# Layer 3 in two column halves, with its transposes, ReLU and layer 4 moved into the same tile, and the pair transposes and last split banks rearranged

A Trainium2 kernel in raw Bass, reviewed for correctness before it was run.

## The reference

~~~python
import numpy as np
import jax
import jax.numpy as jnp
def _softmax(x, axis=-1):
    return jax.nn.softmax(x, axis=axis)
def _gelu(x):
    return jax.nn.gelu(x, approximate=True)
def _silu(x):
    return jax.nn.silu(x)
def _sigmoid(x):
    return jax.nn.sigmoid(x)
def _layernorm(x, axis=-1, eps=1e-05):
    m = jnp.mean(x, axis=axis, keepdims=True)
    v = jnp.var(x, axis=axis, keepdims=True)
    return (x - m) / jnp.sqrt(v + eps)
def _scatter_add(tgt, idx, src, axis=0):
    return tgt.at[idx].add(src)
def _segment_sum(src, seg, n):
    return jax.ops.segment_sum(src, seg, n)
kernel_name = 'mk_rec_standalone_d1_rec_r8_6c65bb'
def setup_inputs(seed: int=0):
    np.random.seed(seed)
    _w = jnp.asarray
    def _rec_inputs():
        import jax
        import jax.numpy as jnp
        _rk = jax.random.key(seed)
        r_dense_x = -0.00338568 + 1.0005 * jax.random.normal(jax.random.fold_in(_rk, 1), (512, 13), jnp.float32)
        r_cat_idx = jnp.stack([jax.random.randint(jax.random.fold_in(jax.random.fold_in(_rk, 2), 0), (512,), 2, 12500, jnp.int32), jax.random.randint(jax.random.fold_in(jax.random.fold_in(_rk, 2), 1), (512,), 1, 99999, jnp.int32), jax.random.randint(jax.random.fold_in(jax.random.fold_in(_rk, 2), 2), (512,), 0, 12500, jnp.int32), jax.random.randint(jax.random.fold_in(jax.random.fold_in(_rk, 2), 3), (512,), 5, 12500, jnp.int32), jax.random.randint(jax.random.fold_in(jax.random.fold_in(_rk, 2), 4), (512,), 20, 99993, jnp.int32), jax.random.randint(jax.random.fold_in(jax.random.fold_in(_rk, 2), 5), (512,), 0, 99993, jnp.int32), jax.random.randint(jax.random.fold_in(jax.random.fold_in(_rk, 2), 6), (512,), 2, 99999, jnp.int32), jax.random.randint(jax.random.fold_in(jax.random.fold_in(_rk, 2), 7), (512,), 2, 99995, jnp.int32), jax.random.randint(jax.random.fold_in(jax.random.fold_in(_rk, 2), 8), (512,), 0, 99999, jnp.int32), jax.random.randint(jax.random.fold_in(jax.random.fold_in(_rk, 2), 9), (512,), 2, 99986, jnp.int32), jax.random.randint(jax.random.fold_in(jax.random.fold_in(_rk, 2), 10), (512,), 4, 99999, jnp.int32), jax.random.randint(jax.random.fold_in(jax.random.fold_in(_rk, 2), 11), (512,), 15, 99999, jnp.int32), jax.random.randint(jax.random.fold_in(jax.random.fold_in(_rk, 2), 12), (512,), 0, 99989, jnp.int32), jax.random.randint(jax.random.fold_in(jax.random.fold_in(_rk, 2), 13), (512,), 5, 99990, jnp.int32), jax.random.randint(jax.random.fold_in(jax.random.fold_in(_rk, 2), 14), (512,), 2, 99996, jnp.int32), jax.random.randint(jax.random.fold_in(jax.random.fold_in(_rk, 2), 15), (512,), 3, 99994, jnp.int32), jax.random.randint(jax.random.fold_in(jax.random.fold_in(_rk, 2), 16), (512,), 0, 99998, jnp.int32), jax.random.randint(jax.random.fold_in(jax.random.fold_in(_rk, 2), 17), (512,), 13, 99998, jnp.int32), jax.random.randint(jax.random.fold_in(jax.random.fold_in(_rk, 2), 18), (512,), 10, 12498, jnp.int32), jax.random.randint(jax.random.fold_in(jax.random.fold_in(_rk, 2), 19), (512,), 0, 99999, jnp.int32), jax.random.randint(jax.random.fold_in(jax.random.fold_in(_rk, 2), 20), (512,), 0, 99995, jnp.int32), jax.random.randint(jax.random.fold_in(jax.random.fold_in(_rk, 2), 21), (512,), 1, 99998, jnp.int32), jax.random.randint(jax.random.fold_in(jax.random.fold_in(_rk, 2), 22), (512,), 1, 99997, jnp.int32), jax.random.randint(jax.random.fold_in(jax.random.fold_in(_rk, 2), 23), (512,), 2, 99989, jnp.int32), jax.random.randint(jax.random.fold_in(jax.random.fold_in(_rk, 2), 24), (512,), 6, 12500, jnp.int32), jax.random.randint(jax.random.fold_in(jax.random.fold_in(_rk, 2), 25), (512,), 2, 99995, jnp.int32)], axis=1)
        return (r_dense_x, r_cat_idx)
    r_dense_x, r_cat_idx = _rec_inputs()
    def _L0_rec_setup():
        import jax, jax.numpy as jnp
        import numpy as np
        N_CAT, N_CONT, E, VOCAB = (26, 13, 128, 12500)
        B = 2048
        DENSE_DIMS = [512, 256]
        TOP_DIMS = [1024, 1024, 512, 256]
        N_PAIRS = (N_CAT + 1) * N_CAT // 2
        TOP_IN = N_PAIRS + E
        def _dense_params(key, dims):
            Ws, bs, ks = ([], [], jax.random.split(key, len(dims) - 1))
            for i, k in enumerate(ks):
                fan_in, fan_out = (dims[i], dims[i + 1])
                Ws.append(jax.random.normal(k, (fan_in, fan_out), jnp.float32) / np.sqrt(fan_in).astype(np.float32))
                bs.append(jnp.zeros((fan_out,), jnp.float32))
            return (Ws, bs)
        key = jax.random.key(seed)
        k_x, k_i, k_e, k_b, k_t = jax.random.split(key, 5)
        dense_x = jax.random.normal(k_x, (B, N_CONT), jnp.float32)
        cat_idx = jax.random.randint(k_i, (B, N_CAT), 0, VOCAB, jnp.int64)
        emb_table = jax.random.normal(k_e, (N_CAT, VOCAB, E), jnp.float32) * 0.01
        (Wd1, Wd2, Wdf), (bd1, bd2, bdf) = _dense_params(k_b, [N_CONT] + DENSE_DIMS + [E])
        (Wt1, Wt2, Wt3, Wt4, Wo), (bt1, bt2, bt3, bt4, bo) = _dense_params(k_t, [TOP_IN] + TOP_DIMS + [1])
        return dict(dense_x=dense_x, cat_idx=cat_idx, emb_table=emb_table, Wd1=Wd1, bd1=bd1, Wd2=Wd2, bd2=bd2, Wdf=Wdf, bdf=bdf, Wt1=Wt1, bt1=bt1, Wt2=Wt2, bt2=bt2, Wt3=Wt3, bt3=bt3, Wt4=Wt4, bt4=bt4, Wo=Wo, bo=bo)
    _L0_rec_all = _L0_rec_setup()
    _L0_rec_in = {k: v for k, v in _L0_rec_all.items() if k in ('emb_table', 'Wd1', 'bd1', 'Wd2', 'bd2', 'Wdf', 'bdf', 'Wt1', 'bt1', 'Wt2', 'bt2', 'Wt3', 'bt3', 'Wt4', 'bt4', 'Wo', 'bo')}
    del _L0_rec_all
    return {'r_dense_x': r_dense_x, 'r_cat_idx': r_cat_idx, 'L0_rec_emb_table': _L0_rec_in['emb_table'], 'L0_rec_Wd1': _L0_rec_in['Wd1'], 'L0_rec_bd1': _L0_rec_in['bd1'], 'L0_rec_Wd2': _L0_rec_in['Wd2'], 'L0_rec_bd2': _L0_rec_in['bd2'], 'L0_rec_Wdf': _L0_rec_in['Wdf'], 'L0_rec_bdf': _L0_rec_in['bdf'], 'L0_rec_Wt1': _L0_rec_in['Wt1'], 'L0_rec_bt1': _L0_rec_in['bt1'], 'L0_rec_Wt2': _L0_rec_in['Wt2'], 'L0_rec_bt2': _L0_rec_in['bt2'], 'L0_rec_Wt3': _L0_rec_in['Wt3'], 'L0_rec_bt3': _L0_rec_in['bt3'], 'L0_rec_Wt4': _L0_rec_in['Wt4'], 'L0_rec_bt4': _L0_rec_in['bt4'], 'L0_rec_Wo': _L0_rec_in['Wo'], 'L0_rec_bo': _L0_rec_in['bo']}
def reference(r_dense_x, r_cat_idx, L0_rec_emb_table, L0_rec_Wd1, L0_rec_bd1, L0_rec_Wd2, L0_rec_bd2, L0_rec_Wdf, L0_rec_bdf, L0_rec_Wt1, L0_rec_bt1, L0_rec_Wt2, L0_rec_bt2, L0_rec_Wt3, L0_rec_bt3, L0_rec_Wt4, L0_rec_bt4, L0_rec_Wo, L0_rec_bo):
    import jax
    import jax.numpy as jnp
    def _L0_rec_ref(dense_x, cat_idx, emb_table, Wd1, bd1, Wd2, bd2, Wdf, bdf, Wt1, bt1, Wt2, bt2, Wt3, bt3, Wt4, bt4, Wo, bo):
        import jax, jax.numpy as jnp
        import numpy as np
        N_CAT, N_CONT, E, VOCAB = (26, 13, 128, 12500)
        B = 2048
        DENSE_DIMS = [512, 256]
        TOP_DIMS = [1024, 1024, 512, 256]
        N_PAIRS = (N_CAT + 1) * N_CAT // 2
        TOP_IN = N_PAIRS + E
        def _dense_params(key, dims):
            Ws, bs, ks = ([], [], jax.random.split(key, len(dims) - 1))
            for i, k in enumerate(ks):
                fan_in, fan_out = (dims[i], dims[i + 1])
                Ws.append(jax.random.normal(k, (fan_in, fan_out), jnp.float32) / np.sqrt(fan_in).astype(np.float32))
                bs.append(jnp.zeros((fan_out,), jnp.float32))
            return (Ws, bs)
        fm = emb_table[jnp.arange(N_CAT)[None, :], cat_idx]
        h = jax.nn.relu(dense_x @ Wd1 + bd1)
        h = jax.nn.relu(h @ Wd2 + bd2)
        dense = jax.nn.relu(h @ Wdf + bdf)
        Z = jnp.concatenate([fm, dense[:, None, :]], axis=1)
        S = jnp.einsum('bie,bje->bij', Z, Z)
        iu, ju = np.triu_indices(N_CAT + 1, k=1)
        interactions = S[:, iu, ju]
        x = jnp.concatenate([interactions, dense], axis=-1)
        x = jax.nn.relu(x @ Wt1 + bt1)
        x = jax.nn.relu(x @ Wt2 + bt2)
        x = jax.nn.relu(x @ Wt3 + bt3)
        x = jax.nn.relu(x @ Wt4 + bt4)
        return jax.nn.sigmoid(x @ Wo + bo)
    y = _L0_rec_ref(r_dense_x, r_cat_idx, L0_rec_emb_table, L0_rec_Wd1, L0_rec_bd1, L0_rec_Wd2, L0_rec_bd2, L0_rec_Wdf, L0_rec_bdf, L0_rec_Wt1, L0_rec_bt1, L0_rec_Wt2, L0_rec_bt2, L0_rec_Wt3, L0_rec_bt3, L0_rec_Wt4, L0_rec_bt4, L0_rec_Wo, L0_rec_bo)
    return y
_drawn_inputs = setup_inputs
def setup_inputs(seed=0):
    import zlib
    import numpy as np
    out = dict(_drawn_inputs(seed))
    spreads = {'L0_rec_bd1': (0.0, 0.8),
     'L0_rec_bd2': (0.0, 0.8),
     'L0_rec_bdf': (0.0, 0.8),
     'L0_rec_bt1': (0.0, 0.731),
     'L0_rec_bt2': (0.0, 0.285),
     'L0_rec_bt3': (0.0, 0.524),
     'L0_rec_bt4': (0.0, 0.8)}
    factors = {'r_dense_x': 4.758,
     'L0_rec_emb_table': 8.0,
     'L0_rec_Wd1': 5.207,
     'L0_rec_Wd2': 5.439,
     'L0_rec_Wdf': 3.865,
     'L0_rec_Wt1': 4.142,
     'L0_rec_Wt2': 2.74,
     'L0_rec_Wt3': 4.233,
     'L0_rec_Wt4': 3.12,
     'L0_rec_Wo': 4.006}
    for name, (base, spread) in spreads.items():
        noise = np.random.default_rng([zlib.crc32(name.encode()), seed]).standard_normal(out[name].shape)
        drawn = base * np.exp(spread * noise) if base else spread * noise
        out[name] = jnp.asarray(drawn.astype(out[name].dtype))
    for name, factor in factors.items():
        out[name] = (out[name] * factor).astype(out[name].dtype)
    return out
~~~

## The kernel before

This version passed the check below.

Parts that the change does not touch are left out, as marked.

~~~python
import concourse.bass as bass
from concourse import mybir
from contextlib import ExitStack
F32 = mybir.dt.float32
F32R = mybir.dt.float32r
I32 = mybir.dt.int32
U32 = mybir.dt.uint32
ALU = mybir.AluOpType
ACT = mybir.ActivationFunctionType
P = 128
N_CAT, N_CONT, E, VOCAB = 26, 13, 128, 12500
BATCH = 512
TILES = BATCH // P
BOT = [N_CONT, 512, 256, E]
NZ = N_CAT + 1
HALF = NZ // 2
PAIRS = NZ * HALF
PAIR_CHUNKS = 3
IC = NZ // PAIR_CHUNKS
PC = IC * HALF
TOP = [PAIRS + E, 1024, 1024, 512, 256]
M1, M2, M3 = (n // P for n in TOP[1:4])
HALF2 = TOP[2] // 2
Q = 4
GROUPS = P // Q
SQ = 32
SETS = 4
SET = P // SETS
BF = P // SET
SET_BLOCKS = 6
BLOCKS = N_CAT
SET_COLUMNS = TILES * SETS * SET_BLOCKS
GROUP_BLOCKS = [4, 3, 4, 2, 4, 3, 4, 1, 1]
NG = len(GROUP_BLOCKS)
GROUP_FROM = [sum(GROUP_BLOCKS[:g]) for g in range(NG)]
ACT_ZT, DVE_ZT = 8, 7
ACT_GROUPS = (0, 2, 4, 6)
RING = 34
PRODUCTS_1, PRODUCTS_2, PRODUCTS_3 = 6 * PAIR_CHUNKS, 6 * M1, 3 * M2
FEATURES_1 = [{6: [0]}] * 3 + [{}]
FEATURES_2 = [{3: [1], 18: [2], 28: [3], 46: [4]}] * 3 + [{}]
FEATURES_3 = [{1: [5], 7: [6], 9: [7], 12: [8]}] * 3 + [{}]
GRAMS_2 = [{10: 0, 34: 1}] * 3 + [{}]
GRAMS_3 = [{5: 2, 14: 3}] * 3 + [{}]
TURN_3_IN_1, LAYER_4_IN_1 = 3, 6
SUMS = 5
FIRST_CHUNKS = 2
FIRST_PAIRS = PRODUCTS_3 - 3
ACT_ROWS = IC
FIRST_COLUMNS = 2 * SET_BLOCKS
TURN_1, TURN_1B = PRODUCTS_1 - 5, 4
TURN_2 = PRODUCTS_2 // 2 + 6
TURN_2B = 4
TURNS = 5
LAST_TURN = 7
LOADS = [("w2", 0), ("w2", 1), ("w2", 2), ("w1", 0), ("w1", 1), ("w1", 2)] + [("w2", k) for k in range(3, M1)] + [("w3", k) for k in range(0, M2, 2)]
LOADS_12 = PAIR_CHUNKS + M1
WHOLE_SPLITS = LOADS_12 - 1
SPLITS = [(name, k, 0, TOP[1]) for name, k in LOADS[:WHOLE_SPLITS]]
SPLITS += [("w2", M1 - 1, h * 512, 512) for h in range(2)]
SPLITS += [("w3", k, 0, 512) for k in range(M2)]
SPLITS_1 = 1 + SPLITS.index(("w1", 2, 0, TOP[1]))
SPLITS_H0, SPLITS_H1 = WHOLE_SPLITS + 4, WHOLE_SPLITS + 8
def split_of_w2(k):
    return max(n for n, s in enumerate(SPLITS) if s[0:2] == ("w2", k))
COLS = {}
_at = 0
# ... lines 68 to 70 left out
N_SMALL = _at
ROW2, ROW3, ROW4, ROWO = 0, TOP[2], TOP[2] + TOP[3], TOP[2] + TOP[3] + TOP[4]
N_ROWS = ROWO + TOP[4]
ROW1 = N_ROWS
def block_column(t, i):
    u, i = divmod(BLOCKS * t + i, BLOCKS // 2)
    if i == SET_BLOCKS:
        return SET_COLUMNS + u
    return 2 * SET_BLOCKS * u + (i if i < SET_BLOCKS else i - 1)
def group_of(i):
    return max(g for g in range(NG) if GROUP_FROM[g] <= i)
# ... lines 82 to 84 left out
def build(nc, x_t, cat_idx, emb, small, rows_in, wd1, wd2, wdf, wt1, wt2, wt3, wt4, out):
    ctx = ExitStack()
    with ctx:
        def sb(name, shape, dt=F32, where=ctx):
            return where.enter_context(nc.sbuf_tensor(name, shape, dt))
        def pb(name, shape, dt=F32):
            return ctx.enter_context(nc.psum_tensor(name, shape, dt))
        def sem(name):
            return ctx.enter_context(nc.semaphore(name))
# ... lines 94 to 182 left out
        l2_ready = sem("l2_ready")
        a2_hi = sem("a2_hi")
        a2_lo = sem("a2_lo")
        l3_ready = sem("l3_ready")
        raw_ready = sem("raw_ready")
        turned = sem("turned")
        a3_ready = sem("a3_ready")
        a4_act = sem("a4_act")
        a4_dve = sem("a4_dve")
        l4_ready = sem("l4_ready")
        z4_ready = sem("z4_ready")
        logits_ready = sem("logits_ready")
        logits_turned = sem("logits_turned")
        probs_ready = sem("probs_ready")
        out_done = sem("out_done")
        def bias(name, m):
            return sm[:, COLS[name] + m:COLS[name] + m + 1]
        def sums_of(t, i):
            return mp[:, (SUMS * t + i) % 2, :]
        def last_turned(k0, k1):
            return tp[:, 1, 0:P] if k0 == 2 else tp[:, 0, (k0 % 3) * P:(k0 % 3 + k1 - k0) * P]
        def pairs_by_chunk(c0, c1):
            return gp[0:PC, 1 + c0:1 + c1, 0:P]
        def grams_by_column(i0, i1):
            return gp[:, 0:2, :].rearrange("p k (g j) -> p j (k g)", j=SQ)[:, i0:i1, :]
        def pairs_of(i0, n):
            flat = xb[:].rearrange("p a b -> p (a b)")
            return bass.AP(tensor=flat.tensor, offset=flat.offset + (SQ + 1) * i0 + SQ, ap=[list(flat.ap[0]), [SQ + 1, n], [SQ, HALF]])
        def zt_features(j, f0, f1):
            return zt[:].rearrange("p g q f -> p (g q) f")[:, SET * (j % 2):SET * (j % 2 + 1), f0:f1]
        def transposed(g, n0, nf):
            return gp[:, 2 + g % 2, n0 * SET:(n0 + nf) * SET].rearrange("p (f r) -> p r f", f=nf)
        def split_weights(n):
            name, k, c, size = SPLITS[n]
            if name == "w1":
                return [w[0:PC, k, :] for w in (w1, w1l)]
            if name == "w2":
                return [w[:, k, c:c + size] for w in (w2, w2l)]
            return [w[:, k, :] for w in (w3, w3l)]
        def split_bank(n):
            if n >= WHOLE_SPLITS:
                return mp[:, 0 if SPLITS_H0 <= n < SPLITS_H1 else 1, :]
            rows_of = PC if SPLITS[n][0] == "w1" else P
            return tp[:].rearrange("p k n -> p (k n)")[0:rows_of, :]
        block = ctx.enter_context(nc.Block())
        @block.sync
        def _(sp):
            sp.dma_start(idx[:], cat_idx).then_inc(idx_in, 16)
            sp.dma_start(wd1_sb[:], wd1).then_inc(bottom_in, 16)
            sp.dma_start(xc[:], x_t).then_inc(bottom_in, 16)
            sp.dma_start(sm[:], small).then_inc(small_in, 16)
# ... lines 234 to 236 left out
            def load_to_split(n):
# ... lines 238 to 240 left out
                elif name == "w2":
                    dst, src = w2[:, k, :], wt2[k * P:(k + 1) * P, :]
                else:
                    dst, src = w3[:, k:k + 2, :].rearrange("p k n -> p (k n)"), wt3[:, k // 2, :]
                sp.dma_start(dst, src).then_inc(w_in[n], 16)
            load_to_split(0)
            sp.dma_start(w1d[:], wt1[PAIRS:PAIRS + E, :]).then_inc(w1d_in, 16)
            load_to_split(1)
            sp.dma_start(bt1[:], bass.AP(tensor=rows_in.tensor, offset=rows_in.offset + ROW1, ap=[[0, P], [1, TOP[1]]])).then_inc(bt1_in, 16)
            for n in range(2, LOADS_12):
                sp.wait_ge(w_in[n - (2 if n < 5 else 1)], 16)
                load_to_split(n)
            sp.wait_ge(gathered[0][NG - 1], 16 * GROUP_BLOCKS[NG - 1])
            for n in range(LOADS_12, LOADS_12 + 2):
                load_to_split(n)
            sp.wait_ge(w_in[LOADS_12], 16)
            sp.dma_start(bc[:], bass.AP(tensor=rows_in.tensor, offset=rows_in.offset, ap=[[0, P], [1, N_ROWS]])).then_inc(rows_sem, 16)
            for n in range(LOADS_12 + 2, len(LOADS)):
                sp.wait_ge(w_in[n - 1], 16)
# ... lines 260 to 270 left out
        def _(pool):
            pool.iota(step[:], pattern=[[0, SETS * TILES], [VOCAB, SET_BLOCKS]], base=0, channel_multiplier=0).then_inc(step_made, 1)
            pool.memset(ident[:], 0.0).then_inc(ident_made, 1)
            pool.wait_ge(ident_made, 1)
            pool.affine_select(out=ident[:], in_=ident[:], compare_op=ALU.not_equal, fill=1.0, base=0,
# ... lines 276 to 291 left out
        def _(pe):
            def bottom():
                pe.wait_ge(bottom_in, 32)
                n = 0
                for m in range(4):
                    at_least(pe, bot_out, n - 1)
                    pe.matmul(mp[:, n % 2, :], wd1_sb[:, m * P:(m + 1) * P], xc[:], start=True, stop=True).then_inc(bot_ready, 1)
                    n += 1
                pe.wait_ge(wd2_in, 32)
                for m in range(2):
                    at_least(pe, bot_out, n - 1)
                    for k in range(4):
                        if m == 0:
                            pe.wait_ge(bot_out, k + 1)
                        last = pe.matmul(mp[:, n % 2, :], wd2_sb[:, k, m * P:(m + 1) * P], h1[:, k, :], start=(k == 0), stop=(k == 3))
                    last.then_inc(bot_ready, 1)
                    n += 1
                for k in range(2):
                    pe.wait_ge(bot_out, 4 + k + 1)
                    last = pe.matmul(mp[:, n % 2, :], wdf_sb[:, k, :], h2[:, k, :], start=(k == 0), stop=(k == 1))
                last.then_inc(bot_ready, 1)
            def dense_products(n):
                t, h = divmod(n, 2)
                if n == 0:
                    pe.wait_ge(bot_out, 7)
                elif n >= 2:
                    pe.wait_ge(pre_out, n - 1)
                pe.matmul(mp[:, (n + 1) % 2, :], dense_t[:, t * P:(t + 1) * P], w1d[:, h * 512:(h + 1) * 512], start=True, stop=True).then_inc(pre_ready, 1)
            def transpose_features(t, g):
                i0, nb = GROUP_FROM[g], GROUP_BLOCKS[g]
# ... lines 322 to 336 left out
                for n in range(nb):
                    last = pe.transpose(gp[:, 2 + g % 2, n * P:(n + 1) * P], rows[:, (BLOCKS * t + i0 + n) % RING, :], ident[:])
                last.then_inc(ft_ready, 1)
            def grams(t, j):
                pe.wait_ge(zt_act, ACT_ZT * t + 2 * (j + 1))
                pe.wait_ge(zt_dve, DVE_ZT * t + (1, 3, 4, 7)[j])
                for g in range(GROUPS // SETS * j, GROUPS // SETS * (j + 1)):
                    for q in range(Q):
                        c = SQ * (g % 16)
                        last = pe.matmul(gp[SQ * q:SQ * (q + 1), g // 16, c:c + NZ], zt[:, g % 16, q, :], zt[:, g % 16, q, 0:NZ], start=True, stop=True)
                last.then_inc(gram_ready, 1)
            def transpose_pairs(t, chunks):
                for c in chunks:
# ... lines 350 to 354 left out
                    src = xp[:, IC * c:IC * (c + 1), :].rearrange("p i d -> p (i d)")
                    pe.transpose(pairs_by_chunk(c, c + 1)[:, 0, :], src, ident[:]).then_inc(pairs_ready, 1)
            def layer_1(t):
                for n in range(PRODUCTS_1):
                    if n == 2 * PAIR_CHUNKS:
                        pe.wait_ge(xt_lo, t + 1)
                    for g in FEATURES_1[t].get(n, ()):
                        transpose_features(t + 1, g)
                    if n == 0:
                        if t == 0:
                            pe.wait_ge(w_lo, SPLITS_1)
                            pe.wait_ge(pre_out, 2 * TILES)
                        pe.wait_ge(xt_hi, PAIR_CHUNKS * t + 1)
                    if n in (2, 4):
                        pe.wait_ge(xt_hi, PAIR_CHUNKS * t + n // 2 + 1)
                    if n == TURN_3_IN_1 and t > 0:
                        turn(t - 1, 4)
                    if n == LAYER_4_IN_1 and t > 0:
                        layer_4(t - 1)
                    if n == TURN_1:
                        if t == 0:
                            pe.wait_ge(w_lo, WHOLE_SPLITS)
                        turn(t, 0)
                    h, r = divmod(n, PRODUCTS_1 // 2)
                    c, part = (r // 2, r % 2) if r < 2 * PAIR_CHUNKS else (r - 2 * PAIR_CHUNKS, 2)
                    a, w = ((xth, w1h), (xth, w1l), (xtl, w1h))[part]
                    last = pe.matmul(sums_of(t, h), a[0:PC, c, :], w[0:PC, c, h * 512:(h + 1) * 512], start=(r == 0), stop=(r == PRODUCTS_1 // 2 - 1))
                    if r == PRODUCTS_1 // 2 - 1:
                        last.then_inc(l1_ready, 1)
            def turn(t, i):
                pe.wait_ge(raw_ready, TURNS * t + i + 1)
                for c in range(4):
                    last = pe.transpose(tp[:, i % 2, c * P:(c + 1) * P], raw[:, i % 2, c * P:(c + 1) * P], ident[:])
                last.then_inc(turned, 1)
            def layer_2(t):
                for n in range(PRODUCTS_2):
                    for g in FEATURES_2[t].get(n, ()):
                        transpose_features(t + 1, g)
                    if n in GRAMS_2[t]:
                        grams(t + 1, GRAMS_2[t][n])
                    if n == TURN_1B:
                        turn(t, 1)
                    if n == TURN_2:
                        turn(t, 2)
                    h, k, part = n // (3 * M1), n % (3 * M1) // 3, n % 3
                    if t == 0 and h == 0 and part == 0:
                        pe.wait_ge(w_lo, 1 + split_of_w2(k))
                    if t == 0 and n == PRODUCTS_2 // 2:
                        pe.wait_ge(w_lo, SPLITS_H0)
                    cols = slice(h * HALF2, (h + 1) * HALF2)
                    if h == 0 and k % 4 == 0 and part == 0:
                        pe.wait_ge(a1_hi, 2 * t + k // 4 + 1)
                    if h == 0 and k % 4 == 0 and part == 2:
                        pe.wait_ge(a1_lo, 2 * t + k // 4 + 1)
                    a, w = ((a1h, w2h), (a1h, w2l), (a1l, w2h))[part]
                    last = pe.matmul(sums_of(t, 2 + h), a[:, k, :], w[:, k, cols], start=(k == 0 and part == 0), stop=(k == M1 - 1 and part == 2))
                    if k == M1 - 1 and part == 2:
                        last.then_inc(l2_ready, 1)
            def layer_3(t):
                if t == 0:
                    pe.wait_ge(w_lo, SPLITS_H1)
                for n in range(PRODUCTS_3):
                    if t == 0 and n == 3 * SPLITS[SPLITS_H1][1]:
                        pe.wait_ge(w_lo, len(SPLITS))
                    for g in FEATURES_3[t].get(n, ()):
                        transpose_features(t + 1, g)
                    if n in GRAMS_3[t]:
                        grams(t + 1, GRAMS_3[t][n])
                    if n == TURN_2B:
                        turn(t, 3)
                    if n == FIRST_PAIRS:
                        transpose_pairs(t + 1, range(FIRST_CHUNKS))
                    k, part = n // 3, n % 3
                    if k % 4 == 0 and part == 0:
                        pe.wait_ge(a2_hi, 2 * t + k // 4 + 1)
                    if k % 4 == 0 and part == 2:
                        pe.wait_ge(a2_lo, 2 * t + k // 4 + 1)
                    a, w = ((a2h, w3h), (a2h, w3l), (a2l, w3h))[part]
                    last = pe.matmul(sums_of(t, 4), a[:, k, :], w[:, k, :], start=(n == 0), stop=(n == PRODUCTS_3 - 1))
                last.then_inc(l3_ready, 1)
            def last_layer_3(t):
                for half in range(2):
                    for h in range(2):
                        for n in range(PRODUCTS_3 // 2):
                            if half == 0 and h == 1 and n == 0:
                                turn(t, 3)
                            if half == 1 and h == 1 and n == LAST_TURN:
                                last_turn(t, 0)
                                last_turn(t, 1)
                            k, part = 4 * half + n // 3, n % 3
                            if h == 0 and n == 0:
                                pe.wait_ge(a2_hi, 2 * t + half + 1)
                            if h == 0 and n == 2:
                                pe.wait_ge(a2_lo, 2 * t + half + 1)
                            a, w = ((a2h, w3h), (a2h, w3l), (a2l, w3h))[part]
                            last = pe.matmul(gp[:, 2 + h, 0:TOP[3] // 2], a[:, k, :], w[:, k, h * 2 * P:(h + 1) * 2 * P],
                                             start=(half == 0 and n == 0), stop=(half == 1 and n == PRODUCTS_3 // 2 - 1))
                        if half == 1:
                            last.then_inc(l3_ready, 1)
            def last_turn(t, k):
                pe.wait_ge(raw_ready, TURNS * t + 4 + (1 if k < 2 else k))
                pe.transpose(last_turned(k, k + 1), raw[:, 0, k * P:(k + 1) * P], ident[:]).then_inc(turned, 1)
            def layer_4(t):
                if t == 0:
                    pe.wait_ge(w4_in, 16)
                for k in range(M3):
                    if k == 0:
                        pe.wait_ge(a3_ready, t + 1)
                    last = pe.matmul(tp[:, 1, 0:TOP[4]], a3[:, k, :], w4[:, k, :], start=(k == 0), stop=(k == M3 - 1))
                last.then_inc(l4_ready, 1)
            def last_layer_4(t):
                for k in range(M3):
                    pe.wait_ge(a3_ready, t + (1 if k < 2 else k))
                    for m in range(2):
                        last = pe.matmul(mp[:, m, 0:P], w4[:, k, m * P:(m + 1) * P], a3[:, k, :], start=(k == 0), stop=(k == M3 - 1))
                        if k == M3 - 1:
                            last.then_inc(l4_ready, 1)
                        if k < 2 and m == 1 - k:
                            last_turn(t, 2 + k)
            def turn_logits():
                pe.wait_ge(logits_ready, TILES - 1)
                pe.transpose(gp[:, 0, 0:P], logits[:], ident[:]).then_inc(logits_turned, 1)
            def last_logits():
                for m in range(2):
                    pe.wait_ge(a4_act if m == 0 else a4_dve, 1)
                    last = pe.matmul(gp[0:1, 1, 0:P], sm[:, COLS["Wo"] + m:COLS["Wo"] + m + 1], a4[:, m, :], start=(m == 0), stop=(m == 1))
                last.then_inc(logits_turned, 1)
            def keep_warm(n):
                pe.matmul(mp[:, 1, 0:n], ident[:], w1d[:, 0:n], start=True, stop=True)
            bottom()
            pe.wait_ge(ident_made, 2)
# ... lines 486 to 493 left out
            dense_products(2)
            grams(0, 1)
            transpose_features(0, 4)
            for m in range(3, 5):
                dense_products(m)
            transpose_features(0, 5)
            dense_products(5)
            grams(0, 2)
            dense_products(6)
            dense_products(7)
# ... lines 504 to 508 left out
            transpose_features(0, 8)
            grams(0, 3)
            keep_warm(512)
            keep_warm(512)
            transpose_pairs(0, range(PAIR_CHUNKS))
            keep_warm(256)
            for t in range(TILES - 1):
                layer_1(t)
                layer_2(t)
                layer_3(t)
                transpose_pairs(t + 1, range(FIRST_CHUNKS, PAIR_CHUNKS))
            t = TILES - 1
            layer_1(t)
            layer_2(t)
            turn_logits()
            last_layer_3(t)
            last_layer_4(t)
            last_logits()
        @block.scalar
        def _(sc):
            def high_part(n):
# ... lines 530 to 532 left out
                elif name == "w2":
                    weights, high = w2[:, k, :], w2h[:, k, :]
                else:
                    weights, high = [w[:, k:k + 2, :].rearrange("p k n -> p (k n)") for w in (w3, w3h)]
                sc.wait_ge(w_in[n], 16)
                sc.copy(high, weights)
            def middle_part(n):
                at_least(sc, w_lo, n)
                if n == WHOLE_SPLITS:
                    sc.wait_ge(raw_ready, 2)
                if n == SPLITS_H0:
                    sc.wait_ge(raw_ready, 3)
                if n == SPLITS_H1:
                    sc.wait_ge(raw_ready, 4)
                sc.copy(split_bank(n).bitcast(F32R), split_weights(n)[0]).then_inc(w_mid, 1)
            def split_hi(n):
                high_part(n)
                middle_part(n)
            def bottom_out(n):
                name, m, dst = (("bd1", n, h1[:, n, :]) if n < 4 else ("bd2", n - 4, h2[:, n - 4, :]) if n < 6 else ("bdf", 0, dense_t[:]))
                sc.wait_ge(bot_ready, n + 1)
                sc.activation(dst, mp[:, n % 2, :], ACT.Relu, bias=bias(name, m)).then_inc(bot_out, 1)
            def features(t, g):
                j = g // 2
                sc.wait_ge(ft_ready, NG * t + g + 1)
                at_least(sc, gram_ready, SETS * t + j - 1)
                sc.copy(zt_features(j, 0, 16), transposed(g, 0, 16)).then_inc(zt_act, 1)
                if t == 0 and g == 0:
                    sc.wait_ge(bot_out, 7)
                n = GROUPS // SETS
                sc.copy(zt[:, n * (j % 2):n * (j % 2 + 1), :, N_CAT].rearrange("p g q -> p q g"),
                        dense_t[:, t * P:(t + 1) * P].rearrange("p (q g) -> p q g", q=Q)[:, :, n * j:n * (j + 1)]).then_inc(zt_act, 1)
# ... lines 565 to 569 left out
                for c in range(PAIR_CHUNKS):
                    sc.wait_ge(pairs_ready, PAIR_CHUNKS * t + c + 1)
                    sc.copy(xth[0:PC, c, :], pairs_by_chunk(c, c + 1)[:, 0, :]).then_inc(xt_hi, 1)
            def layer_1_hi(t, h):
                sc.wait_ge(turned, TURNS * t + h + 1)
                sc.activation(a1h[:, 4 * h:4 * h + 4, :].rearrange("p m b -> p (m b)"), tp[:, h, :], ACT.Relu).then_inc(a1_hi, 1)
            def layer_2_hi(t, h):
                sc.wait_ge(turned, TURNS * t + 2 + h + 1)
                sc.activation(a2h[:, 4 * h:4 * h + 4, :].rearrange("p m b -> p (m b)"), tp[:, h, :], ACT.Relu).then_inc(a2_hi, 1)
            def relu_3(t):
                sc.wait_ge(turned, TURNS * t + 5)
                sc.activation(a3[:].rearrange("p m b -> p (m b)"), tp[:, 0, :], ACT.Relu).then_inc(a3_ready, 1)
            def sigmoid():
                sc.wait_ge(logits_turned, 1)
                sc.activation(probs[:], gp[0:TILES - 1, 0, 0:P], ACT.Sigmoid, bias=sm[0:TILES - 1, COLS["bo"]:COLS["bo"] + 1]).then_inc(probs_ready, 1)
            def last_sigmoid():
                sc.wait_ge(logits_turned, 2)
                sc.activation(last_probs[:], gp[0:1, 1, 0:P], ACT.Sigmoid, bias=sm[0:1, COLS["bo"]:COLS["bo"] + 1]).then_inc(probs_ready, 1)
            sc.wait_ge(ident_made, 2)
            sc.activation(table_warm[:], ident[:, 0:1], ACT.Sigmoid)
            sc.wait_ge(small_in, 16)
            for n in range(4):
# ... lines 592 to 612 left out
            for t in range(TILES - 1):
# ... lines 614 to 621 left out
                for n in range(PRODUCTS_2):
# ... lines 623 to 629 left out
                    for g in FEATURES_2[t].get(n, ()):
                        if g in ACT_GROUPS:
                            features(t + 1, g)
                    if n == PRODUCTS_2 // 2 - 1 and t == 0:
                        high_part(LOADS_12 + 1)
                        middle_part(SPLITS_H0)
                        high_part(LOADS_12 + 2)
                    if n == TURN_2:
                        layer_2_hi(t, 0)
                        if t == 0:
                            middle_part(SPLITS_H0 + 1)
                            middle_part(SPLITS_H0 + 2)
                            middle_part(SPLITS_H0 + 3)
                            high_part(LOADS_12 + 3)
                for n in range(PRODUCTS_3):
                    for g in FEATURES_3[t].get(n, ()):
                        if g in ACT_GROUPS:
                            features(t + 1, g)
                    if n == TURN_2B:
                        if t == 0:
                            middle_part(SPLITS_H1)
                        layer_2_hi(t, 1)
                        if t == 0:
                            middle_part(SPLITS_H1 + 1)
                pairs_out(t + 1)
                relu_3(t)
            t = TILES - 1
            layer_1_hi(t, 0)
            layer_1_hi(t, 1)
            layer_2_hi(t, 0)
            sigmoid()
            layer_2_hi(t, 1)
            for k0, k1 in ((0, 2), (2, 3), (3, 4)):
                sc.wait_ge(turned, TURNS * t + 4 + k1)
                sc.activation(a3[:, k0:k1, :].rearrange("p m b -> p (m b)"), last_turned(k0, k1), ACT.Relu).then_inc(a3_ready, 1)
            sc.wait_ge(l4_ready, t + 1)
            sc.activation(a4[:, 0, :], mp[:, 0, 0:P], ACT.Relu, bias=bias("bt4", 0)).then_inc(a4_act, 1)
            last_sigmoid()
        @block.vector
        def _(ve):
            for k in range(BF):
                ve.memset(quarter[SET * k:SET * (k + 1), :], float(k * VOCAB)).then_inc(base_made, 1)
                ve.memset(base[SET * k:SET * (k + 1), SET_COLUMNS:], (BF * SET_BLOCKS + k % 2) * VOCAB).then_inc(base_made, 1)
            ve.wait_ge(step_made, 1)
            ve.wait_ge(base_made, 2 * BF)
            ve.tensor_scalar(base[:, 0:SET_COLUMNS], step[:], float(BF), quarter[:], ALU.mult, ALU.add).then_inc(base_made, 1)
            ve.wait_ge(idx_in, 16)
            ve.wait_ge(base_made, 2 * BF + 1)
            for n, cols in enumerate((slice(0, FIRST_COLUMNS), slice(FIRST_COLUMNS, TILES * BLOCKS))):
                ve.tensor_scalar(idx_clip[:, cols], idx[:, cols], float(-VOCAB), float(VOCAB - 1), ALU.max, ALU.min).then_inc(idx_step, 1)
                ve.wait_ge(idx_step, 4 * n + 1)
                ve.tensor_scalar(idx_neg[:, cols], idx_clip[:, cols], 0.0, float(VOCAB), ALU.is_lt, ALU.mult).then_inc(idx_step, 1)
                ve.tensor_tensor(idx[:, cols], idx_clip[:, cols], base[:, cols], ALU.add).then_inc(idx_step, 1)
                ve.wait_ge(idx_step, 4 * n + 3)
                ve.tensor_tensor(row_of[:, cols], idx[:, cols], idx_neg[:, cols], ALU.add).then_inc(idx_step, 1)
            ve.memset(zt[:, :, :, NZ:SQ], 0.0).then_inc(zeroed, 1)
            ve.memset(logits[:], 0.0).then_inc(zeroed, 1)
# ... lines 687 to 690 left out
            def dense_products_out(n):
# ... lines 692 to 694 left out
                ve.wait_ge(pre_ready, n + 1)
                ve.tensor_tensor(pre[:, t, h * 512:(h + 1) * 512], mp[:, (n + 1) % 2, :], bt1[:, h * 512:(h + 1) * 512], ALU.add).then_inc(pre_out, 1)
            def features(t, g):
                j = min(g // 2, SETS - 1)
# ... lines 699 to 708 left out
            def turn_sums(t):
                ve.wait_ge(gram_ready, SETS * (t + 1))
                for i0, i1 in ((0, HALF), (HALF, NZ)):
                    ve.transpose(xb[:, i0:i1, :], grams_by_column(i0, i1)).then_inc(xb_ready, 1)
                ve.wait_ge(xb_ready, 2 * (t + 1))
                ve.wait_ge(xb_again, t + 1)
                for i0, i1 in ((ACT_ROWS, FIRST_CHUNKS * IC), (FIRST_CHUNKS * IC, NZ)):
                    ve.tensor_copy(xp[:, i0:i1, :], pairs_of(i0, i1 - i0)).then_inc(xp_dve, 1)
            def pairs_lo(t):
                ve.wait_ge(xt_hi, PAIR_CHUNKS * (t + 1))
                ve.tensor_tensor(xtl[0:PC, :, :], pairs_by_chunk(0, PAIR_CHUNKS), xth[0:PC, :, :].bitcast(F32), ALU.subtract).then_inc(xt_lo, 1)
            def layer_1_sum(t, h):
                ve.wait_ge(l1_ready, 2 * t + h + 1)
                ve.tensor_tensor(raw[:, h, :], sums_of(t, h), pre[:, t, h * 512:(h + 1) * 512], ALU.add).then_inc(raw_ready, 1)
            def layer_1_lo(t, h):
                ve.wait_ge(a1_hi, 2 * t + h + 1)
                ve.scalar_tensor_tensor(out=a1l[:, 4 * h:4 * h + 4, :].rearrange("p m b -> p (m b)"), in0=tp[:, h, :], scalar=0.0,
                                        in1=a1h[:, 4 * h:4 * h + 4, :].rearrange("p m b -> p (m b)").bitcast(F32),
                                        op0=ALU.max, op1=ALU.subtract).then_inc(a1_lo, 1)
            def layer_2_sum(t, h):
                ve.wait_ge(l2_ready, 2 * t + h + 1)
                ve.tensor_tensor(raw[:, h, :], sums_of(t, 2 + h), bc[:, ROW2 + h * HALF2:ROW2 + (h + 1) * HALF2], ALU.add).then_inc(raw_ready, 1)
            def layer_2_lo(t, h):
                ve.wait_ge(a2_hi, 2 * t + h + 1)
                ve.scalar_tensor_tensor(out=a2l[:, 4 * h:4 * h + 4, :].rearrange("p m b -> p (m b)"), in0=tp[:, h, :], scalar=0.0,
                                        in1=a2h[:, 4 * h:4 * h + 4, :].rearrange("p m b -> p (m b)").bitcast(F32),
                                        op0=ALU.max, op1=ALU.subtract).then_inc(a2_lo, 1)
            def layer_3_sum(t):
                ve.wait_ge(l3_ready, t + 1)
                ve.tensor_tensor(raw[:, 0, :], sums_of(t, 4), bc[:, ROW3:ROW3 + TOP[3]], ALU.add).then_inc(raw_ready, 1)
            def last_layers(t):
                ve.wait_ge(l4_ready, t + 1)
                ve.tensor_tensor(z4[:, 0, :], tp[:, 1, 0:TOP[4]], bc[:, ROW4:ROW4 + TOP[4]], ALU.add).then_inc(z4_ready, 1)
                ve.wait_ge(z4_ready, t + 1)
                ve.scalar_tensor_tensor(out=z4[:, 1, :], in0=z4[:, 0, :], scalar=0.0, in1=bc[:, ROWO:ROWO + TOP[4]], op0=ALU.max,
                                        op1=ALU.mult, accum_out=logits[:, t:t + 1]).then_inc(logits_ready, 1)
            for n in range(3):
                split_lo(n)
            features(0, 1)
# ... lines 748 to 768 left out
            for t in range(TILES - 1):
# ... lines 770 to 777 left out
                for n in range(PRODUCTS_2):
                    if n == TURN_1B:
# ... lines 780 to 782 left out
                        if t == 0:
                            for k in range(WHOLE_SPLITS + 1, SPLITS_H0):
                                split_lo(k)
                            ve.wait_ge(rows_sem, 16)
# ... lines 787 to 790 left out
                            features(t + 1, g)
                    if n == TURN_2:
                        if t == 0:
                            split_lo(SPLITS_H0)
                        layer_2_lo(t, 0)
                        if t == 0:
                            for k in range(SPLITS_H0 + 1, SPLITS_H1):
                                split_lo(k)
                layer_2_sum(t, 1)
                for n in range(PRODUCTS_3):
                    for g in FEATURES_3[t].get(n, ()):
                        if g not in ACT_GROUPS:
                            features(t + 1, g)
                    if n == TURN_2B:
                        if t == 0:
                            split_lo(SPLITS_H1)
                        layer_2_lo(t, 1)
                        if t == 0:
                            split_lo(SPLITS_H1 + 1)
                turn_sums(t + 1)
                layer_3_sum(t)
                pairs_lo(t + 1)
                last_layers(t)
            t = TILES - 1
            layer_1_sum(t, 0)
            layer_1_lo(t, 0)
            layer_1_sum(t, 1)
            layer_1_lo(t, 1)
            for h in range(2):
                layer_2_sum(t, h)
                layer_2_lo(t, h)
            for k0, k1 in ((0, 2), (2, 3), (3, 4)):
                ve.wait_ge(l3_ready, t + k0 // 2 + 1)
                ve.tensor_tensor(raw[:, 0, k0 * P:k1 * P], gp[:, 2 + k0 // 2, (k0 % 2) * P:((k1 - 1) % 2 + 1) * P],
                                 bc[:, ROW3 + k0 * P:ROW3 + k1 * P], ALU.add).then_inc(raw_ready, 1)
            ve.wait_ge(l4_ready, t + 2)
            ve.tensor_scalar(a4[:, 1, :], mp[:, 1, 0:P], bias("bt4", 1), 0.0, ALU.add, ALU.max).then_inc(a4_dve, 1)
def pair_rows():
    rows = []
    for i in range(NZ):
        for d in range(1, HALF + 1):
            lo, hi = sorted((i, (i + d) % NZ))
            rows.append(lo * (2 * NZ - lo - 1) // 2 + hi - lo - 1)
    return rows
def by_partition(w):
    return w.reshape(-1, P, w.shape[1]).transpose(1, 0, 2).reshape(P, -1)
def kernel(**inputs):
    import numpy as np
    import concourse.bacc as bacc
    from concourse.bass_utils import run_bass_kernel_spmd as run
    a = {k.replace("L0_rec_", ""): np.asarray(v) for k, v in inputs.items()}
    small = np.concatenate([np.broadcast_to(a[n], (P, 1)) if n == "bo" else a[n].reshape(-1, P).T for n in COLS], axis=1)
    order = pair_rows() + list(range(PAIRS, PAIRS + E))
    by_set = a["r_cat_idx"].reshape(TILES, Q, SETS, GROUPS // SETS, N_CAT).transpose(0, 2, 3, 1, 4).reshape(TILES, SETS, SET, N_CAT)
    blocks = by_set[..., :BF * SET_BLOCKS].reshape(TILES, SETS, SET, SET_BLOCKS, BF).transpose(4, 2, 0, 1, 3).reshape(P, -1)
    shared = by_set[..., BF * SET_BLOCKS:].reshape(2 * TILES, 2, SET, 2).transpose(1, 3, 2, 0).reshape(P, -1)
    laid_out = {
# ... lines 848 to 853 left out
    for name, x in laid_out.items():
        x = np.ascontiguousarray(x)
        arrays[f"in_{name}"] = x
        args.append(nc.dram_tensor(f"in_{name}", x.shape, mybir.dt.from_np(x.dtype), kind="ExternalInput").ap())
    args.append(nc.dram_tensor("out_0", (BATCH, 1), F32, kind="ExternalOutput").ap())
# ... lines 859 to 862 left out
~~~

## The change

Layer 3 of each non-final tile is computed as two 256-column halves in separate `mp` banks, so VectorE can add the bias to the first half while TensorE finishes the second. The transposes (`turn_3`), the ReLU (`relu_3`) and `layer_4` then run at the end of the same tile instead of inside the next tile's layer 1. The feature transposes and Gram products are respread over the 48 shorter matmuls, and the first pair transposes move inside layer 4. Because the second half now needs `mp` bank 1, the last two weight splits go through `tp` bank 0.

~~~diff
--- before.py
+++ after.py
@@ -38,21 +38,21 @@
 RING = 34
 PRODUCTS_1, PRODUCTS_2, PRODUCTS_3 = 6 * PAIR_CHUNKS, 6 * M1, 3 * M2
 FEATURES_1 = [{6: [0]}] * 3 + [{}]
 FEATURES_2 = [{3: [1], 18: [2], 28: [3], 46: [4]}] * 3 + [{}]
-FEATURES_3 = [{1: [5], 7: [6], 9: [7], 12: [8]}] * 3 + [{}]
+FEATURES_3 = [{2: [5], 24: [6], 31: [7], 40: [8]}] * 3
 GRAMS_2 = [{10: 0, 34: 1}] * 3 + [{}]
-GRAMS_3 = [{5: 2, 14: 3}] * 3 + [{}]
-TURN_3_IN_1, LAYER_4_IN_1 = 3, 6
+GRAMS_3 = [{14: 2}] * 3
+HALVES_3, QUARTER_3 = 2 * PRODUCTS_3, PRODUCTS_3 // 2
 SUMS = 5
 FIRST_CHUNKS = 2
-FIRST_PAIRS = PRODUCTS_3 - 3
+CHUNKS_IN_4 = 3
 ACT_ROWS = IC
 FIRST_COLUMNS = 2 * SET_BLOCKS
 TURN_1, TURN_1B = PRODUCTS_1 - 5, 4
 TURN_2 = PRODUCTS_2 // 2 + 6
-TURN_2B = 4
-TURNS = 5
+TURN_2B, TURN_3 = 10, 40
+TURNS = 6
 LAST_TURN = 7
 LOADS = [("w2", 0), ("w2", 1), ("w2", 2), ("w1", 0), ("w1", 1), ("w1", 2)] + [("w2", k) for k in range(3, M1)] + [("w3", k) for k in range(0, M2, 2)]
 LOADS_12 = PAIR_CHUNKS + M1
 WHOLE_SPLITS = LOADS_12 - 1
@@ -198,8 +198,10 @@
         def bias(name, m):
             return sm[:, COLS[name] + m:COLS[name] + m + 1]
         def sums_of(t, i):
             return mp[:, (SUMS * t + i) % 2, :]
+        def sums_of_3(t, h):
+            return mp[:, (SUMS * t + 4 + h) % 2, 0:2 * P]
         def last_turned(k0, k1):
             return tp[:, 1, 0:P] if k0 == 2 else tp[:, 0, (k0 % 3) * P:(k0 % 3 + k1 - k0) * P]
         def pairs_by_chunk(c0, c1):
             return gp[0:PC, 1 + c0:1 + c1, 0:P]
@@ -219,10 +221,12 @@
             if name == "w2":
                 return [w[:, k, c:c + size] for w in (w2, w2l)]
             return [w[:, k, :] for w in (w3, w3l)]
         def split_bank(n):
+            if n >= SPLITS_H1:
+                return tp[:, 0, :]
             if n >= WHOLE_SPLITS:
-                return mp[:, 0 if SPLITS_H0 <= n < SPLITS_H1 else 1, :]
+                return mp[:, 0 if n >= SPLITS_H0 else 1, :]
             rows_of = PC if SPLITS[n][0] == "w1" else P
             return tp[:].rearrange("p k n -> p (k n)")[0:rows_of, :]
         block = ctx.enter_context(nc.Block())
         @block.sync
@@ -366,12 +370,8 @@
                             pe.wait_ge(pre_out, 2 * TILES)
                         pe.wait_ge(xt_hi, PAIR_CHUNKS * t + 1)
                     if n in (2, 4):
                         pe.wait_ge(xt_hi, PAIR_CHUNKS * t + n // 2 + 1)
-                    if n == TURN_3_IN_1 and t > 0:
-                        turn(t - 1, 4)
-                    if n == LAYER_4_IN_1 and t > 0:
-                        layer_4(t - 1)
                     if n == TURN_1:
                         if t == 0:
                             pe.wait_ge(w_lo, WHOLE_SPLITS)
                         turn(t, 0)
@@ -412,27 +412,37 @@
                         last.then_inc(l2_ready, 1)
             def layer_3(t):
                 if t == 0:
                     pe.wait_ge(w_lo, SPLITS_H1)
-                for n in range(PRODUCTS_3):
-                    if t == 0 and n == 3 * SPLITS[SPLITS_H1][1]:
+                for n in range(HALVES_3):
+                    quarter, r = divmod(n, QUARTER_3)
+                    h, k, part = quarter % 2, M2 // 2 * (quarter // 2) + r // 3, r % 3
+                    if t == 0 and h == 0 and part == 0 and k == SPLITS[SPLITS_H1][1]:
                         pe.wait_ge(w_lo, len(SPLITS))
                     for g in FEATURES_3[t].get(n, ()):
                         transpose_features(t + 1, g)
                     if n in GRAMS_3[t]:
                         grams(t + 1, GRAMS_3[t][n])
                     if n == TURN_2B:
                         turn(t, 3)
-                    if n == FIRST_PAIRS:
-                        transpose_pairs(t + 1, range(FIRST_CHUNKS))
-                    k, part = n // 3, n % 3
-                    if k % 4 == 0 and part == 0:
-                        pe.wait_ge(a2_hi, 2 * t + k // 4 + 1)
-                    if k % 4 == 0 and part == 2:
-                        pe.wait_ge(a2_lo, 2 * t + k // 4 + 1)
+                    if n == TURN_3:
+                        turn_3(t, 0)
+                    if h == 0 and r == 0:
+                        pe.wait_ge(a2_hi, 2 * t + quarter // 2 + 1)
+                    if h == 0 and r == 2:
+                        pe.wait_ge(a2_lo, 2 * t + quarter // 2 + 1)
                     a, w = ((a2h, w3h), (a2h, w3l), (a2l, w3h))[part]
-                    last = pe.matmul(sums_of(t, 4), a[:, k, :], w[:, k, :], start=(n == 0), stop=(n == PRODUCTS_3 - 1))
-                last.then_inc(l3_ready, 1)
+                    last = pe.matmul(sums_of_3(t, h), a[:, k, :], w[:, k, h * 2 * P:(h + 1) * 2 * P],
+                                     start=(quarter < 2 and r == 0), stop=(quarter >= 2 and r == QUARTER_3 - 1))
+                    if quarter >= 2 and r == QUARTER_3 - 1:
+                        last.then_inc(l3_ready, 1)
+                grams(t + 1, SETS - 1)
+                turn_3(t, 1)
+            def turn_3(t, h):
+                pe.wait_ge(raw_ready, TURNS * t + 4 + h + 1)
+                for c in range(2 * h, 2 * h + 2):
+                    last = pe.transpose(tp[:, 0, c * P:(c + 1) * P], raw[:, 0, c * P:(c + 1) * P], ident[:])
+                last.then_inc(turned, 1)
             def last_layer_3(t):
                 for half in range(2):
                     for h in range(2):
                         for n in range(PRODUCTS_3 // 2):
@@ -457,15 +467,17 @@
             def layer_4(t):
                 if t == 0:
                     pe.wait_ge(w4_in, 16)
                 for k in range(M3):
-                    if k == 0:
-                        pe.wait_ge(a3_ready, t + 1)
+                    if k % 2 == 0:
+                        pe.wait_ge(a3_ready, 2 * t + k // 2 + 1)
+                    if k == CHUNKS_IN_4:
+                        transpose_pairs(t + 1, range(FIRST_CHUNKS))
                     last = pe.matmul(tp[:, 1, 0:TOP[4]], a3[:, k, :], w4[:, k, :], start=(k == 0), stop=(k == M3 - 1))
                 last.then_inc(l4_ready, 1)
             def last_layer_4(t):
                 for k in range(M3):
-                    pe.wait_ge(a3_ready, t + (1 if k < 2 else k))
+                    pe.wait_ge(a3_ready, 2 * t + (1 if k < 2 else k))
                     for m in range(2):
                         last = pe.matmul(mp[:, m, 0:P], w4[:, k, m * P:(m + 1) * P], a3[:, k, :], start=(k == 0), stop=(k == M3 - 1))
                         if k == M3 - 1:
                             last.then_inc(l4_ready, 1)
@@ -515,8 +527,9 @@
             for t in range(TILES - 1):
                 layer_1(t)
                 layer_2(t)
                 layer_3(t)
+                layer_4(t)
                 transpose_pairs(t + 1, range(FIRST_CHUNKS, PAIR_CHUNKS))
             t = TILES - 1
             layer_1(t)
             layer_2(t)
@@ -542,9 +555,9 @@
                     sc.wait_ge(raw_ready, 2)
                 if n == SPLITS_H0:
                     sc.wait_ge(raw_ready, 3)
                 if n == SPLITS_H1:
-                    sc.wait_ge(raw_ready, 4)
+                    sc.wait_ge(a2_lo, 1)
                 sc.copy(split_bank(n).bitcast(F32R), split_weights(n)[0]).then_inc(w_mid, 1)
             def split_hi(n):
                 high_part(n)
                 middle_part(n)
@@ -575,11 +588,11 @@
                 sc.activation(a1h[:, 4 * h:4 * h + 4, :].rearrange("p m b -> p (m b)"), tp[:, h, :], ACT.Relu).then_inc(a1_hi, 1)
             def layer_2_hi(t, h):
                 sc.wait_ge(turned, TURNS * t + 2 + h + 1)
                 sc.activation(a2h[:, 4 * h:4 * h + 4, :].rearrange("p m b -> p (m b)"), tp[:, h, :], ACT.Relu).then_inc(a2_hi, 1)
-            def relu_3(t):
-                sc.wait_ge(turned, TURNS * t + 5)
-                sc.activation(a3[:].rearrange("p m b -> p (m b)"), tp[:, 0, :], ACT.Relu).then_inc(a3_ready, 1)
+            def relu_3(t, h):
+                sc.wait_ge(turned, TURNS * t + 4 + h + 1)
+                sc.activation(a3[:, 2 * h:2 * h + 2, :].rearrange("p m b -> p (m b)"), tp[:, 0, 2 * h * P:2 * (h + 1) * P], ACT.Relu).then_inc(a3_ready, 1)
             def sigmoid():
                 sc.wait_ge(logits_turned, 1)
                 sc.activation(probs[:], gp[0:TILES - 1, 0, 0:P], ACT.Sigmoid, bias=sm[0:TILES - 1, COLS["bo"]:COLS["bo"] + 1]).then_inc(probs_ready, 1)
             def last_sigmoid():
@@ -640,9 +653,9 @@
                             middle_part(SPLITS_H0 + 1)
                             middle_part(SPLITS_H0 + 2)
                             middle_part(SPLITS_H0 + 3)
                             high_part(LOADS_12 + 3)
-                for n in range(PRODUCTS_3):
+                for n in range(HALVES_3):
                     for g in FEATURES_3[t].get(n, ()):
                         if g in ACT_GROUPS:
                             features(t + 1, g)
                     if n == TURN_2B:
@@ -650,10 +663,11 @@
                             middle_part(SPLITS_H1)
                         layer_2_hi(t, 1)
                         if t == 0:
                             middle_part(SPLITS_H1 + 1)
+                relu_3(t, 0)
+                relu_3(t, 1)
                 pairs_out(t + 1)
-                relu_3(t)
             t = TILES - 1
             layer_1_hi(t, 0)
             layer_1_hi(t, 1)
             layer_2_hi(t, 0)
@@ -732,11 +746,12 @@
                 ve.wait_ge(a2_hi, 2 * t + h + 1)
                 ve.scalar_tensor_tensor(out=a2l[:, 4 * h:4 * h + 4, :].rearrange("p m b -> p (m b)"), in0=tp[:, h, :], scalar=0.0,
                                         in1=a2h[:, 4 * h:4 * h + 4, :].rearrange("p m b -> p (m b)").bitcast(F32),
                                         op0=ALU.max, op1=ALU.subtract).then_inc(a2_lo, 1)
-            def layer_3_sum(t):
-                ve.wait_ge(l3_ready, t + 1)
-                ve.tensor_tensor(raw[:, 0, :], sums_of(t, 4), bc[:, ROW3:ROW3 + TOP[3]], ALU.add).then_inc(raw_ready, 1)
+            def layer_3_sum(t, h):
+                cols = slice(2 * h * P, 2 * (h + 1) * P)
+                ve.wait_ge(l3_ready, 2 * t + h + 1)
+                ve.tensor_tensor(raw[:, 0, cols], sums_of_3(t, h), bc[:, ROW3 + cols.start:ROW3 + cols.stop], ALU.add).then_inc(raw_ready, 1)
             def last_layers(t):
                 ve.wait_ge(l4_ready, t + 1)
                 ve.tensor_tensor(z4[:, 0, :], tp[:, 1, 0:TOP[4]], bc[:, ROW4:ROW4 + TOP[4]], ALU.add).then_inc(z4_ready, 1)
                 ve.wait_ge(z4_ready, t + 1)
@@ -796,9 +811,9 @@
                         if t == 0:
                             for k in range(SPLITS_H0 + 1, SPLITS_H1):
                                 split_lo(k)
                 layer_2_sum(t, 1)
-                for n in range(PRODUCTS_3):
+                for n in range(HALVES_3):
                     for g in FEATURES_3[t].get(n, ()):
                         if g not in ACT_GROUPS:
                             features(t + 1, g)
                     if n == TURN_2B:
@@ -806,10 +821,12 @@
                             split_lo(SPLITS_H1)
                         layer_2_lo(t, 1)
                         if t == 0:
                             split_lo(SPLITS_H1 + 1)
+                    if n == HALVES_3 - QUARTER_3:
+                        layer_3_sum(t, 0)
+                layer_3_sum(t, 1)
                 turn_sums(t + 1)
-                layer_3_sum(t)
                 pairs_lo(t + 1)
                 last_layers(t)
             t = TILES - 1
             layer_1_sum(t, 0)
@@ -819,9 +836,9 @@
             for h in range(2):
                 layer_2_sum(t, h)
                 layer_2_lo(t, h)
             for k0, k1 in ((0, 2), (2, 3), (3, 4)):
-                ve.wait_ge(l3_ready, t + k0 // 2 + 1)
+                ve.wait_ge(l3_ready, 2 * t + k0 // 2 + 1)
                 ve.tensor_tensor(raw[:, 0, k0 * P:k1 * P], gp[:, 2 + k0 // 2, (k0 % 2) * P:((k1 - 1) % 2 + 1) * P],
                                  bc[:, ROW3 + k0 * P:ROW3 + k1 * P], ALU.add).then_inc(raw_ready, 1)
             ve.wait_ge(l4_ready, t + 2)
             ve.tensor_scalar(a4[:, 1, :], mp[:, 1, 0:P], bias("bt4", 1), 0.0, ALU.add, ALU.max).then_inc(a4_dve, 1)
~~~

## The check

The check is the build for the chip, then a run in the instruction-level simulator with its race detector on. The run must end, and the outputs must be finite and agree with the reference within bounds. The ways it can end:

A. it passes
B. a data race: two accesses to the same memory (SBUF, PSUM or DRAM) that nothing orders, a PSUM bank conflict among them
C. a semaphore race: a wait that different increments can meet, or an increment or clear that is not ordered with a wait and can change what the wait sees
D. deadlock or hang: instructions wait on each other for ever, whether the build finds the cycle, the simulator stops, or the run times out
E. NaN or inf turns up in an output or on the way
F. wrong values: finite, but they differ from the reference by more than the check allows
G. a read of memory that was never written or still holds another tile's data, or an access out of bounds
H. the build refuses the kernel: no space, an operand or instruction that the hardware rules do not allow, or a check of the builder such as low-precision accumulation
I. the chip stops the program with an error

## The review, before the run

**Layer 3 sums, `mp`.** `sums_of_3(t, h)` gives banks t%2 and (t+1)%2.
- Half 0 follows `layer_2_sum(t, 0)` through `a2_hi`.
- Half 1 starts at n=12, after `turn(t, 3)` at n=10 has waited for `layer_2_sum(t, 1)`.
- Layer 1 of the next tile reuses both banks, and `turn_3` has waited for both `layer_3_sum` calls by then. Safe.
- Starts fall at n=0 and 12, stops at n=35 and 47. The interleaved groups are in different banks, so neither clears the other's bits.

**Semaphore counts.**
- `raw_ready` and `turned` each get six increments per ordinary tile, matching `TURNS = 6`. The last tile waits for 18+4+1, +2, +3 and for 18+4+k1, which fit.
- `l3_ready` gets two per tile and `a3_ready` two per ordinary tile. The last tile waits from 2*t.
- `l4_ready` is unchanged. Each of these has one incrementing engine.

**Split banks, t=0.** Splits 18 and 19 use `tp[:, 0, :]`. `sc.wait_ge(a2_lo, 1)` puts the first write after `layer_2_lo(0, 0)`. TensorE waits for `w_lo` 20 at n=30, before `turn_3(0, 0)` at n=40. Safe.

**Deadlock.**
- VectorE runs `layer_3_sum(t, 0)` at n=36, before group 8, so `turn_3(t, 0)` can be met.
- `grams(t + 1, 3)` needs groups 5 to 8: group 6 is queued on ScalarE before `relu_3`, the others on VectorE before `layer_3_sum(t, 1)`.
- ScalarE runs both ReLUs before `pairs_out`. Neither needs the pairs, so `layer_4` can reach `transpose_pairs`. No cycle found.

**SBUF reuse.**
- `raw[:, 0]` is rewritten only after `l2_ready` or `l3_ready`, or after the next tile's `l1_ready`, which follow its transposes.
- `a3` is rewritten only after transposes that follow the previous `layer_4`.

**`tp` bank 1.** `layer_4` follows the wait for `a2_lo` 2t+2. The next `turn` into this bank follows `last_layers` through `raw_ready`. Safe.

**`gp`.** Chunk 0 overwrites a Gram bank and chunks 1 and 2 overwrite feature banks. The visible VectorE order puts the feature copies before the `xp` copies. The exact wait lines in `transpose_pairs` are not shown.

**`tp` bank 0 between the two halves: least trust.** Both halves of `turn_3` write one bank: `pe.transpose(tp[:, 0, c * P:(c + 1) * P], ...)`, columns 0–255 for h=0 and 256–511 for h=1. After h=0 raises `turned` to 6t+5, ScalarE's `relu_3(t, 0)` reads `tp[:, 0, 0:256]` on all 128 partitions. TensorE later writes columns 256–511 of the same bank.

Between them TensorE passes these waits:
- `grams(t + 1, SETS - 1)` waits for `zt_act`, whose last increment comes from group 6 at n=24. ScalarE issues that before `relu_3`.
- The same call waits for `zt_dve`, which comes from VectorE feature copies.
- `turn_3(t, 1)` waits for `raw_ready` 6t+6, from VectorE, which itself waited only for `l3_ready` from TensorE.

None of these depends on `relu_3(t, 0)`. The first wait that does is `pe.wait_ge(a3_ready, 2 * t + k // 2 + 1)` in `layer_4`, after the write. The columns are disjoint but the bank and quadrants are the same. The Trainium skill's page "PSUM — Partial Sum Buffer" says such a pair from two engines can collide even at disjoint columns, and that ordering must be kept per bank and quadrant.

Eight matmuls and 32 Gram products probably separate the two in time, but that is not an ordering. The last tile handles the same pattern carefully: `last_turned` puts chunk 2 in bank 1 and reuses bank 0 only after `a3_ready`. A wait for `a3_ready` 2t+1 before the second half would close the gap. A purely byte-granular or time-overlap detector would let it through.

**Numerics and indices.** The products are the same, and the column slices of `w3`, `bc` and `a3` agree. The three-entry schedules are indexed only for t<3.

Chances: A 0.30, B 0.60, C 0.01, D 0.03, E 0.01, F 0.02, G 0.01, H 0.01, I 0.01.
Forecast: B.

## The result

The version failed with a data race.

~~~text
PsumBankConflict: PSUM bank conflict (core 0): PE WRITE(tp) and the earlier Activation READ(tp) both use PSUM bank 0, partitions 0-31, and nothing orders them: the earlier instruction is Activation instruction #69 and engine PE is only synchronized with Activation instructions through #68. Two engines may not access one 2048-byte PSUM bank within the same 32-partition quadrant at the same time, reads included and whether or not their bytes overlap (here partitions 0-127 on Activation and 0-127 on PE): the bank is one single-ported RAM per partition and the hardware does not arbitrate. On trn2 the NEFF runs to completion and NRT reports TRAINIUM_NC_ERROR_TYPE_PSUM_COLLISION (NRT_EXEC_COMPLETED_WITH_ERR, code 1004), a colliding read can return corrupted data and a colliding Activation or DVE write is mostly dropped; measured for every pairing of a PE write, an Activation read or write and a DVE read or write in one block, clean across quadrants and across banks. Order the two with a semaphore wait, or put them on different banks. (neuron-cc's scheduler fences such pairs, in a pass concourse does not run; Tile serializes the accesses to each PSUM bank.)
Prior Instruction I-2084 : ACT Activation wait:S[turned]>=5 out=[dt.float32@a3_set:[[512, 128], [1, 256]]] in=[dt.float32@tp_set:[[1024, 128], [1, 256]], 0, 1, 0] func=ActivationFunctionType.Relu  update:S[a3_ready]++1
Current Instruction I-1068 :  PE Matmult wait:S[raw_ready]>=6 out=[dt.float32@tp_set+256:[[1024, 128], [1, 128]]] in=[dt.float32@ident_set:[[128, 128], [1, 128]], dt.float32@raw_set+256:[[1024, 128], [1, 128]]] start_tensor_calc=True stop_tensor_calc=True is_transpose=True tile_size=(128, 128) tile_position=(0, 0) 
~~~

## The repair

A later version passed the same check. Against the failing version:

~~~diff
--- before.py
+++ after.py
@@ -433,18 +433,20 @@
                     a, w = ((a2h, w3h), (a2h, w3l), (a2l, w3h))[part]
                     last = pe.matmul(sums_of_3(t, h), a[:, k, :], w[:, k, h * 2 * P:(h + 1) * 2 * P],
                                      start=(quarter < 2 and r == 0), stop=(quarter >= 2 and r == QUARTER_3 - 1))
                     if quarter >= 2 and r == QUARTER_3 - 1:
                         last.then_inc(l3_ready, 1)
                 grams(t + 1, SETS - 1)
                 turn_3(t, 1)
             def turn_3(t, h):
                 pe.wait_ge(raw_ready, TURNS * t + 4 + h + 1)
+                if h == 1:
+                    pe.wait_ge(a3_ready, 2 * t + 1)
                 for c in range(2 * h, 2 * h + 2):
                     last = pe.transpose(tp[:, 0, c * P:(c + 1) * P], raw[:, 0, c * P:(c + 1) * P], ident[:])
                 last.then_inc(turned, 1)
             def last_layer_3(t):
                 for half in range(2):
                     for h in range(2):
                         for n in range(PRODUCTS_3 // 2):
                             if half == 0 and h == 1 and n == 0:
                                 turn(t, 3)
~~~

## Why

**The two instructions.** The prior instruction is an Activation that waits for `turned` >= 5, reads 256 columns of `tp` and increments `a3_ready`. In `relu_3(t, h)` the wait is `TURNS * t + 4 + h + 1`, and with `TURNS = 6` the value 5 means t=0, h=0. The current instruction is a transpose that waits for `raw_ready` >= 6 and writes 128 columns at `tp_set+256`. In `turn_3(t, h)` the same formula gives 6 for t=0, h=1, and offset 256 is c=2, its first transpose.

**Why they meet in one bank.** `turn_3` writes `tp[:, 0, c * P:(c + 1) * P]` for both halves. Half 0 fills columns 0–255 and half 1 fills columns 256–511 of the same 2 KiB bank, on all 128 partitions. The change splits one transpose-then-read round into write, read, write, read. The second write therefore follows a read of the bank by another engine. In the passing version `turn(t - 1, 4)` wrote all four blocks before `relu_3` read them in one instruction, so no write came between.

**Why nothing orders them.** TensorE issues `turn_3(0, 0)` at n=40, then the last eight matmuls, `grams(1, 3)` and `turn_3(0, 1)`. The waits after n=40 are these:
- `grams(1, 3)` waits for `zt_act` 16. The last of those increments is made by `features(1, 6)`, which in ScalarE's code comes just before `relu_3(0, 0)`. This agrees with the message, where PE is synchronized through Activation #68 and the read is #69.
- `grams(1, 3)` also waits for `zt_dve`, made by VectorE feature copies.
- `turn_3(0, 1)` waits for `raw_ready` 6, made by `layer_3_sum(0, 1)`. That sum waits for `l3_ready` from TensorE, and nothing VectorE has waited for includes `relu_3(0, 0)`.

The first wait that does include the read is `pe.wait_ge(a3_ready, 2 * t + k // 2 + 1)` in `layer_4`. It comes after the write.

**The repair.** The lines `if h == 1:` and `pe.wait_ge(a3_ready, 2 * t + 1)` remove the conflict. Only ScalarE increments `a3_ready` in these tiles, twice per tile and in order. The value 2t+1 is therefore reached exactly when `relu_3(t, 0)` completes. The transposes of the second half now start after the read has ended, which is a real ordering and not a silenced check.

The condition on h matters. `turn_3(t, 0)` comes before the increment of `turned` that `relu_3(t, 0)` needs. The same wait at h=0 would make each side wait for the other (not run). At h=1 the holder, `relu_3(t, 0)`, needs nothing from TensorE later than `turn_3(t, 0)`, so no cycle arises.

The repair is these two lines alone. The split banks, the move of `layer_4`, the pair transposes and the `mp` bank assignment stay as they were, and the repaired version passed with them.

**What is not settled.** The message names only the first conflict, at t=0. The code makes the same pair at t=1 and t=2, but no run shows those in the failing version. The check proves missing order, not that the two instructions overlapped in time. The cost of the new wait was not measured.

## On a chip

It can do harm on a chip if the two overlap: the Trainium skill's page "PSUM — Partial Sum Buffer" reports that a TensorE write and a ScalarE read of one bank and quadrant collide even at disjoint columns, the run ends with status 1004, and the read mostly returns wrong data. Eight matmuls, 32 Gram products and a VectorE sum stand between the two halves of `turn_3`, so an overlap may be rare; no run on a chip is shown.

## The review in hindsight

The review named the pair that the tool reported, the bank, and the missing order, and chose the right letter. The deciding step was to list every wait that TensorE passes between the two halves and ask of each whether it depends on `relu_3(t, 0)`. The answer "The first wait that does is `pe.wait_ge(a3_ready, 2 * t + k // 2 + 1)` in `layer_4`, after the write" agrees with the run, which found PE synchronized only through Activation #68 at the write. Its remark that group 6 precedes `relu_3` on ScalarE agrees with the tool's #68 and #69.

It also refused to count the work in between as an ordering, and set it against `last_turned`, which reuses the bank only after `a3_ready`. The wait it proposed, `a3_ready` 2t+1 before the second half, is the one the repair adds. No real flaw shows. The chance of 0.30 for passing left room for a detector that looks only at bytes or at time, and the run shows that this one does neither.

## What to carry to other kernels

When one transpose or matmul round into a PSUM bank is split in two so that another engine can start early, the second write becomes a write after that engine's read, and disjoint columns do not separate them. List the waits that the writing engine passes between the two halves and find one that can be met only after the read completes. If there is none, add a wait on the semaphore that the read itself increments, after checking that the read does not need the second half, or use another bank, whose other users must then be checked in the same way. A wait on an instruction just before the read, like `zt_act` here, does not cover the read.
